# A change to a kernel

A Trainium2 kernel in raw Bass. Each change is traced through the code before it is run; then its result is given, and at the end why.

## The kernel

This version passes the check below. Parts that the changes do not touch are left out, as marked.

~~~python
from contextlib import ExitStack
import numpy as np
import concourse.bass as bass
import concourse.mybir as mybir
P = 128
D = 128
H = 4
C = D // H
RBF = 64
G = 4
R = 8
VR = 1
# ... lines 13 to 27 left out
def at2(i, g, back=0):
    return 2 * i + (g + 3 - back)
def at8(i, k, back=0):
    return 8 * i + (k + 9 - back)
def landed(i, n=1, back=0):
    return (16 * n) * i + (16 * n) * (2 - back)
def start_counts(eng, groups=(), steps=(), dmas=(), n=1):
    for s in groups:
        eng.sem_inc(s, 2)
    for s in steps:
        eng.sem_inc(s, 8)
    for s in dmas:
        eng.sem_inc(s, 16 * n)
def scattered_at(i, n, back=0):
    return (16 * n) * i + (16 * n * (1 - back) + 16)
def first_dma(pool, s, ph, sems):
    for n, sem in enumerate(sems):
        pool.dma_start(ph.sb(f"first{n}", [P, 1])[:], s.eps[:]).then_inc(sem, 16)
def in_rounds(eng, iters, *stages, apart=0):
    lead, lag = max(o for _, o in stages), max(-o for _, o in stages)
    first, last = (lag + 1) // 2, iters - (lead + apart + 1) // 2
    last = max(first, last)
    def one(i, r):
        for stage, o in stages:
            g = (r + o) % 2
            di = (r + o - g) // 2
            if not isinstance(i, int) or 0 <= i + di < iters:
                stage(i + di if di else i, g)
    for n in range(-lead, 2 * first):
        one(n // 2, n % 2)
    if first < last:
        with eng.Fori(first, last) as i:
            one(i, 0)
            one(i, 1)
    for n in range(2 * last, 2 * iters + lag):
        one(n // 2, n % 2)
def now(eng, value):
    return value if isinstance(value, int) else eng.snap(eng.to_reg(value))
class Kept:
    pass
class Phase:
# ... lines 69 to 78 left out
    def two(self, name, shape, dt=F32):
        return [self.sb(f"{name}{g}", shape, dt) for g in range(2)]
    def banks(self):
        return [self.ctx.enter_context(self.nc.psum_tensor(f"{self.name}_bank{j}", [P, G * D], F32)) for j in range(8)]
    def sem(self, name):
        self.sems.append(self.nc.alloc_semaphore(f"{self.name}_{name}"))
        return self.sems[-1]
    def sem2(self, name):
        return [self.sem(f"{name}{g}") for g in range(2)]
def rows4(bank):
    return bank[:].rearrange("p (k d) -> p k d", k=G)
def setup_phase(nc, s, a):
    T, N = s.T, s.N
    with Phase(nc, "setup") as ph:
        loaded, made, mult, moved, calc = (ph.sem(n) for n in ("loaded", "made", "multiplied", "moved", "calc"))
# ... lines 94 to 100 left out
        bank = ph.banks()
# ... lines 102 to 211 left out
def of_block(table, row, s):
    return table[bass.ds(row, s.block), :].rearrange("(p k) d -> p k d", k=R)
def store_block(sp, s, table, rows, ready, stored, i, g):
    row, done = now(sp, dense_row(s, i, g)), now(sp, at2(i, g))
    for sem in ready:
        sp.wait_ge(sem, done)
    if isinstance(i, int) and (i, g) == (s.blocks // 2 - 1, 1):
        sp.wait_ge(stored[0], landed(i))
    sp.dma_start(of_block(table, row, s), rows[g][:]).then_inc(stored[g], 16)
def scales(dve, mv, sd, rs, nb, sd_done, rs_done, nb_done, i, g):
    dve.wait_ge(sd_done, at2(i, g))
    dve.wait_ge(nb_done, at2(i, g, back=2))
# ... lines 224 to 230 stand in the diff
    ins.then_inc(out_done, 1)
def dense0_phase(nc, s, a):
    with Phase(nc, "dense0") as ph:
        xT_bank, Y_bank = ([ph.ctx.enter_context(nc.psum_tensor(f"dense0_{n}{g}", [P, R, D], F32)) for g in range(2)] for n in ("xT_bank", "Y_bank"))
        x_in, xT, Y, x1 = (ph.two(n, [P, R, D]) for n in ("x_in", "xT", "Y", "x1"))
        stats, mv = ph.two("stats", [P, R, 6]), ph.two("mv", [P, R, 2])
        sd, rs, nb = ph.two("sd", [P, R]), ph.two("rs", [P, R]), ph.two("nb", [P, R])
        x_loaded, x1_stored, zeroed = ph.sem2("x_loaded"), ph.sem2("x1_stored"), ph.sem("zeroed")
        transposed, xT_copied, product, Y_done, stat_done, aggr_done, sd_done, rs_done, nb_done, x1_done = (ph.sem(n) for n in (
            "transposed", "xT_copied", "product", "Y_done", "stat_done", "aggr_done", "sd_done", "rs_done", "nb_done", "x1_done"))
        iters = s.blocks // 2
        zero_rows = P * s.zrows
        with nc.Block() as block:
            @block.sync
            def _(sp):
                start_counts(sp, dmas=x_loaded + x1_stored)
                def load(i, g):
                    row, freed = now(sp, dense_row(s, i, g)), now(sp, at2(i, g, back=2))
                    sp.wait_ge(transposed, freed)
                    sp.dma_start(x_in[g][:], of_block(a["x"], row, s)).then_inc(x_loaded[g], 16)
                def store(i, g):
# ... lines 252 to 265 left out
            def _(pe):
# ... lines 267 to 279 left out
                in_rounds(pe, iters, (multiply, 0), (turn, 2))
            @block.scalar
            def _(act):
                start_counts(act, [xT_copied, sd_done, x1_done])
                def copy_turned(i, g):
                    act.wait_ge(transposed, at2(i, g))
                    act.wait_ge(product, at2(i, g, back=2))
                    act.activation(xT[g][:], xT_bank[g][:], ACT.Copy).then_inc(xT_copied, 1)
                def root_of_variance(i, g):
                    act.wait_ge(aggr_done, at2(i, g))
                    act.wait_ge(rs_done, at2(i, g, back=2))
# ... lines 291 to 297 stand in the diff
            def _(dve):
                start_counts(dve, [Y_done, stat_done, aggr_done, rs_done, nb_done])
                def rows(i, g):
                    dve.wait_ge(product, at2(i, g))
                    dve.wait_ge(x1_done, at2(i, g, back=2))
                    dve.tensor_tensor(Y[g][:], Y_bank[g][:], s.br_all[:].rearrange("p (a d) -> p a d", a=1).to_broadcast([P, R, D]), ALU.add).then_inc(Y_done, 1)
                    dve.wait_ge(Y_done, at2(i, g))
                    dve.wait_ge(nb_done, at2(i, g, back=2))
                    rowstats(dve, Y[g], stats[g], mv[g], stat_done, aggr_done, i, g)
                def scale(i, g):
                    dve.wait_ge(x1_done, at2(i, g, back=2))
                    scales(dve, mv[g], sd[g], rs[g], nb[g], sd_done, rs_done, nb_done, i, g)
                in_rounds(dve, iters, (scale, -1), (rows, 0))
def forward_attention_phase(nc, s, a, layer):
    first = layer == 0
    T, iters = s.T, s.T // (2 * G)
    W, hw, table, rows_out, x_src = (W0, C + 1, s.state0, s.root0, a["x"]) if first else (W2, D + 1, s.state2, s.own2, s.x2)
    A = H * hw
    with Phase(nc, f"fwd{layer}") as ph:
        bank = ph.banks()
# ... lines 318 to 320 left out
        st = ph.two("st", [P, G, W])
# ... lines 322 to 335 left out
        max_done, scaled, decayed, acc_done, cut_ready, cleared = (ph.sem(n) for n in ("max_done", "scaled", "decayed", "acc_done", "cut_ready", "cleared"))
# ... lines 337 to 342 left out
        with nc.Block() as block:
            @block.gpsimd
            def _(pool):
                limit = pool.to_reg(s.N - 1)
                with pool.Fori(0, iters) as i:
                    for g in range(2):
                        column, freed, stored, ready = (now(pool, v) for v in (i * (4 * G) + g * 2 * G, at2(i, g, back=2), landed(i, back=1), 2 * i + (g + 1)))
# ... lines 350 to 407 left out
            def _(act):
# ... lines 409 to 431 left out
                def weigh(i, g):
                    weights(i, g)
                    act.wait_ge(exp_done, at2(i, g))
                    for k in range(G):
                        act.wait_ge(values_done, at8(i, g * G + k))
                        for h in range(H):
                            ins = act.activation(wt[g][:, k, 1, h * hw:h * hw + D], bank[2 + k][:, h * D:(h + 1) * D], ACT.Copy,
                                                 scale=wt[g][:, k, 1, (h + 1) * hw - 1:(h + 1) * hw])
# ... lines 440 to 532 left out
def patch_phase(nc, s, table, W, hw):
# ... lines 534 to 537 left out
    with Phase(nc, f"patch{W}") as ph:
        bank = ph.banks()
# ... lines 540 to 543 left out
        head_loaded, loaded, turned, calc, exp_done, joined, stored = (
# ... lines 545 to 608 left out
        with nc.Block() as block:
            @block.gpsimd
            def _(pool):
                pool.indirect_dma_start(flat, bass.IndirectOffsetOnAxis(ap=s.head_row[:], axis=0), head_out[:], None,
# ... lines 613 to 615 left out
                pool.wait_ge(stored, 32)
def backward0_phase(nc, s, a):
    T, iters, hw = s.T, s.T // (2 * G), C + 1
    with Phase(nc, "bwd0") as ph:
        bank = ph.banks()
        st, root, src_rows = ph.two("st", [P, G, W0]), ph.two("root", [P, G, D]), ph.two("src_rows", [P, G, P], I32)
# ... lines 622 to 638 stand in the diff
            return (T - G - g * G) - (2 * G) * i
        with nc.Block() as block:
            @block.sync
            def _(sp):
                start_counts(sp, dmas=edge_loaded + src_loaded)
                start_counts(sp, dmas=loaded, n=2)
                def load(i, g):
                    t, freed = now(sp, first_step(i, g)), now(sp, at2(i, g, back=2))
                    sp.wait_ge(Y_done, freed)
                    sp.dma_start(st[g][:], s.state0[:, bass.ds(t, G), :]).then_inc(loaded[g], 16)
                    sp.dma_start(root[g][:], s.root0[:, bass.ds(t, G), :]).then_inc(loaded[g], 16)
                    sp.wait_ge(equal_done, freed)
                    src_of_steps = a["src_steps"][bass.ds(t, G), :].rearrange("k p -> (k p)").rearrange("(a n) -> a n", a=1)
                    sp.dma_start(src_rows[g][:].rearrange("q k p -> q (k p)"), src_of_steps.to_broadcast([P, G * P])).then_inc(src_loaded[g], 16)
                    sp.wait_ge(hid_done, freed)
                    sp.dma_start(edgeT[g][:], a["edge_steps"][:, bass.ds(t, G), :]).then_inc(edge_loaded[g], 16)
                in_rounds(sp, iters, (load, 0))
            @block.gpsimd
            def _(pool):
# ... lines 658 to 660 left out
                def scatter_late(i, g):
                    t, freed, group, spread_late = (now(pool, v) for v in (first_step(i, g), scattered_at(i, G, back=1), at2(i, g), at8(i, g * G + 1)))
# ... lines 663 to 673 left out
                def scatter(g, pair):
# ... lines 675 to 700 left out
            def _(pe):
# ... lines 702 to 726 left out
                def merge(i, g):
                    pe.wait_ge(msg_done, at2(i, g))
                    pe.wait_ge(equal_done, at2(i, g))
                    pe.wait_ge(merge_copied, at2(i, g, back=1))
                    for k in range(G):
                        other = k ^ 1
                        pe.matmul(bank[6][:, k * D:(k + 1) * D], equal[g][:, k, :], msg[g][:, k, :], start=True, stop=False)
                        ins = pe.matmul(bank[6][:, k * D:(k + 1) * D], cross[g][:, other, :], msg[g][:, other, :], start=False, stop=True)
                    ins.then_inc(merge_done, 1)
# ... lines 736 to 742 stand in the diff
                    act.wait_ge(add_ready, read)
                    act.activation(srcs[g][:], s.src_f[:, bass.ds(t, G)], ACT.Copy)
                    act.activation(to_trash[g][:], s.to_trash[:, bass.ds(t, G)], ACT.Copy).then_inc(srcs_ready, 1)
                def copy_hidden(i, g):
                    act.wait_ge(hid_done, at2(i, g))
                    act.wait_ge(filt_done, at2(i, g, back=2))
                    act.activation(hid[g][:], rows4(bank[2]), ACT.Relu, bias=s.b1[:]).then_inc(hid_copied, 1)
                def root_of_variance(i, g):
# ... lines 751 to 756 stand in the diff
                    act.activation(filt[g][:], rows4(bank[3]), ACT.Copy).then_inc(filt_copied, 1)
                def copy_turned(i, g):
                    act.wait_ge(x1T_done, at2(i, g))
                    act.wait_ge(h_done, at2(i, g, back=2))
                    act.activation(x1T[g][:], rows4(bank[4]), ACT.Copy).then_inc(x1T_copied, 1)
                def copy_merged(i, g):
# ... lines 763 to 772 stand in the diff
                def rows(i, g):
                    t, spread_read = now(dve, first_step(i, g)), now(dve, at8(i, g * G + G - 1, back=2 * G))
                    dve.wait_ge(spread, spread_read)
                    dve.tensor_copy(inner[g][:], s.inner[:, bass.ds(t, G)]).then_inc(meta_ready, 1)
                    dve.wait_ge(loaded[g], landed(i, 2))
# ... lines 778 to 789 stand in the diff
                    dve.wait_ge(src_loaded[g], landed(i))
                    dve.wait_ge(merge_done, at2(i, g, back=2))
                    own = srcs[g][:].rearrange("p (k a) -> p k a", a=1).to_broadcast([P, G, P])
                    dve.tensor_tensor(equal[g][:], src_rows[g][:], own, ALU.is_equal)
                    dve.tensor_tensor(cross[g][:, 0::2, :], src_rows[g][:, 1::2, :], own[:, 0::2, :], ALU.is_equal)
                    dve.tensor_tensor(cross[g][:, 1::2, :], src_rows[g][:, 0::2, :], own[:, 1::2, :], ALU.is_equal).then_inc(equal_done, 1)
                    dve.wait_ge(equal_done, at2(i, g))
                    for k in range(G):
                        dve.tensor_tensor_reduce(out=earlier[g][:, k, :], in0=equal[g][:, k, :], in1=s.lower[:], scale=1.0, scalar=0.0,
                                                 op0=ALU.mult, op1=ALU.add, accum_out=dup[g][:, k:k + 1])
                    dve.tensor_reduce(dup_pair[g][:], cross[g][:, 0::2, :], X, ALU.add).then_inc(dup_done, 1)
                    dve.wait_ge(dup_done, at2(i, g))
                    dve.tensor_tensor(dup[g][:, 0::2], dup[g][:, 0::2], dup_pair[g][:], ALU.add).then_inc(dup_summed, 1)
                    dve.wait_ge(dup_summed, at2(i, g))
                    dve.scalar_tensor_tensor(add_f[g][:], dup[g][:], 1.0, to_trash[g][:], ALU.min, ALU.mult).then_inc(idx_sum, 1)
                def indices(i, g):
# ... lines 806 to 822 stand in the diff
        later = x[g][:, k + 1, :] if k < G - 1 else x[1 - g][:, 0, :]
        dve.wait_ge(cleared, 1)
        if k == G - 1:
            dve.wait_ge(rows_done, group)
            dve.wait_ge(meta_ready, group)
        dve.wait_ge(spread, before[G - 1 - k])
        dve.copy_predicated(x[g][:, k, :], inner[g][:, k:k + 1].to_broadcast([P, D]), later).then_inc(spread, 1)
def norm_rows(dve, act_sd, Y, out, mv, sd, rs, rs_done, out_done, i, g):
    dve.wait_ge(act_sd, at2(i, g))
    dve.reciprocal(rs[:], sd[:]).then_inc(rs_done, 1)
    dve.wait_ge(rs_done, at2(i, g))
    for k in range(G):
        ins = dve.tensor_scalar(out[:, k, :], Y[:, k, :], mv[:, k, 0:1], rs[:, k:k + 1], ALU.subtract, ALU.mult)
    ins.then_inc(out_done, 1)
def dense1_phase(nc, s, a):
    iters = s.blocks // 2
    with Phase(nc, "dense1") as ph:
        xin, agg = ph.two("xin", [P, R, D]), ph.two("agg", [P, R, D])
        Y = [ph.two(f"Y{j}", [P, R, D]) for j in range(3)]
        out = [ph.two(f"out{j}", [P, R, D]) for j in range(3)]
        stats, mv, sd, rs, nb = ([ph.two(f"{n}{j}", [P, R] + w) for j in range(3)] for n, w in (("stats", [6]), ("mv", [2]), ("sd", []), ("rs", []), ("nb", [])))
        loaded, stored = ph.sem2("loaded"), [ph.sem2(f"stored{j}") for j in range(3)]
        Y_done, stat_done, aggr_done, sd_done, rs_done, nb_done, out_done, last_done = ([ph.sem(f"{n}{j}") for j in range(3)] for n in (
            "Y_done", "stat_done", "aggr_done", "sd_done", "rs_done", "nb_done", "out_done", "last_done"))
        tables = (s.x2, s.x3, s.out)
        with nc.Block() as block:
            @block.sync
            def _(sp):
                start_counts(sp, dmas=loaded, n=2)
                start_counts(sp, dmas=stored[0] + stored[1] + stored[2])
                def load(i, g):
                    row, freed = now(sp, dense_row(s, i, g)), now(sp, at2(i, g, back=2))
                    sp.wait_ge(Y_done[0], freed)
                    sp.dma_start(xin[g][:], of_block(s.x1, row, s)).then_inc(loaded[g], 16)
                    sp.dma_start(agg[g][:], of_block(s.agg1, row, s)).then_inc(loaded[g], 16)
                def store(j):
# ... lines 859 to 882 left out
            def _(dve):
                start_counts(dve, [*stat_done, *aggr_done, *rs_done, *nb_done, *last_done])
                def statistics(j):
# ... lines 886 to 890 left out
                def scale(j):
                    def work(i, g):
                        dve.wait_ge(out_done[j], at2(i, g, back=2))
                        scales(dve, mv[j][g], sd[j][g], rs[j][g], nb[j][g], sd_done[j], rs_done[j], nb_done[j], i, g)
                        dve.wait_ge(stored[j][g], landed(i, back=1))
                        if j < 2:
                            dve.wait_ge(Y_done[j + 1], at2(i, g, back=2))
                        for k in range(R - VR, R):
                            ins = dve.tensor_scalar(out[j][g][:, k, :], Y[j][g][:, k, :], mv[j][g][:, k, 0:1], rs[j][g][:, k:k + 1], ALU.subtract, ALU.mult)
                        ins.then_inc(last_done[j], 1)
                    return work
                in_rounds(dve, iters, (scale(0), -1), (scale(1), -3), (scale(2), -5), (statistics(0), 0), (statistics(1), -2), (statistics(2), -4))
            @block.scalar
            def _(act):
                start_counts(act, [*sd_done, *out_done])
                def root_of_variance(j):
# ... lines 907 to 911 left out
                def normalise(j):
                    def work(i, g):
                        act.wait_ge(stored[j][g], landed(i, back=1))
                        if j < 2:
                            act.wait_ge(Y_done[j + 1], at2(i, g, back=2))
                        scale_rows(act, Y[j][g], out[j][g], rs[j][g], nb[j][g], nb_done[j], out_done[j], i, g, rows=R - VR)
                    return work
                act.activation(ph.sb("warm", [P, 1])[:], s.eps[:], ACT.Sqrt)
                in_rounds(act, iters, (normalise(0), -1), (normalise(1), -3), (root_of_variance(0), 0),
                          (normalise(2), -5), (root_of_variance(1), -2), (root_of_variance(2), -4))
def backward2_phase(nc, s, a):
    T, iters, hw = s.T, s.T // (2 * G), D + 1
    with Phase(nc, "bwd2") as ph:
        bank = ph.banks()
# ... lines 926 to 936 stand in the diff
            @block.sync
            def _(sp):
                start_counts(sp, dmas=loaded, n=2)
                def load(i, g):
                    t, freed = now(sp, first_step(i, g)), now(sp, at2(i, g, back=2))
                    sp.wait_ge(part_done, freed)
                    sp.dma_start(st[g][:], s.state2[:, bass.ds(t, G), :]).then_inc(loaded[g], 16)
                    sp.wait_ge(base_done, freed)
                    sp.dma_start(own[g][:], s.own2[:, bass.ds(t, G), :]).then_inc(loaded[g], 16)
                in_rounds(sp, iters, (load, 0))
            @block.gpsimd
            def _(pool):
                limit = pool.to_reg(s.N - 1)
                start_counts(pool, [end_ready, base_done])
                first_dma(pool, s, ph, scattered)
                def add_bias(i, g):
                    pool.wait_ge(loaded[g], landed(i, 2))
                    pool.wait_ge(sum_done, at2(i, g, back=2))
                    pool.tensor_tensor(base[g][:], own[g][:], s.bt_all[:].rearrange("p (a d) -> p a d", a=1).to_broadcast([P, G, D]), ALU.add).then_inc(base_done, 1)
                def scatter(i, g):
                    t, freed, group, ready = (now(pool, v) for v in (first_step(i, g), scattered_at(i, G, back=1), at2(i, g), at8(i, g * G + G - 1)))
                    pool.wait_ge(scattered[g], freed)
                    pool.tensor_copy(end_idx[g][:], s.end_idx[:, bass.ds(t, G)]).then_inc(end_ready, 1)
                    pool.wait_ge(end_ready, 3)
                    pool.wait_ge(end_ready, group)
                    pool.wait_ge(spread, ready)
# ... lines 963 to 969 stand in the diff
            def _(pe):
                start_counts(pe, [sum_done])
                def total(i, g):
                    pe.wait_ge(base_done, at2(i, g))
                    pe.wait_ge(part_done, at2(i, g))
                    pe.wait_ge(rows_done, at2(i, g, back=2))
                    pe.matmul(bank[g][:], s.ident[:], base[g][:], start=True, stop=False)
                    for h in range(H):
                        ins = pe.matmul(bank[g][:], s.ident[:], part[g][:, :, h, :], start=False, stop=(h == H - 1))
                    ins.then_inc(sum_done, 1)
# ... lines 980 to 1002 stand in the diff
                    t, spread_read = now(dve, first_step(i, g)), now(dve, at8(i, g * G + G - 1, back=2 * G))
                    dve.wait_ge(spread, spread_read)
                    dve.tensor_copy(inner[g][:], s.inner[:, bass.ds(t, G)]).then_inc(meta_ready, 1)
                    dve.wait_ge(loaded[g], landed(i, 2))
                    sums = st[g][:, :, 0:H * hw].rearrange("p k (h w) -> p k h w", h=H)
                    dve.reciprocal(inv[g][:], sums[:, :, :, D]).then_inc(inv_done, 1)
                    dve.wait_ge(inv_done, at2(i, g))
                    dve.wait_ge(sum_done, at2(i, g, back=2))
                    for k in range(G):
                        ins = dve.tensor_tensor(part[g][:, k], sums[:, k, :, 0:D], inv[g][:, k, :].rearrange("p (h a) -> p h a", a=1).to_broadcast([P, H, D]), ALU.mult)
# ... lines 1013 to 1026 stand in the diff
        bank = ph.banks()
        xs, xd, xsT, xdT, old = (ph.two(n, [P, G, D]) for n in ("xs", "xd", "xsT", "xdT", "old"))
        idx, same4, st = ph.two("idx", [P, 2 * G], I32), ph.two("same4", [P, G]), ph.two("st", [P, G, W3])
        idx_ready, gathered, own_loaded, st_stored = ph.sem("idx_ready"), ph.sem2("gathered"), ph.sem2("own_loaded"), ph.sem2("st_stored")
        transposed, xT_copied, rows_done, same_ready, decayed, acc_done, cnt_done, cleared = (
            ph.sem(n) for n in ("transposed", "xT_copied", "rows_done", "same_ready", "decayed", "acc_done", "cnt_done", "cleared"))
        with nc.Block() as block:
            @block.gpsimd
            def _(pool):
                limit = pool.to_reg(s.N - 1)
                def gather(i, g):
                    column, freed, ready = (now(pool, v) for v in (i * (4 * G) + g * 2 * G, at2(i, g, back=2), 2 * i + (g + 1)))
# ... lines 1039 to 1047 left out
            def _(sp):
                start_counts(sp, dmas=own_loaded)
                def load(i, g):
                    t, freed = now(sp, i * (2 * G) + g * G), now(sp, at2(i, g, back=2))
                    sp.wait_ge(transposed, freed)
                    sp.dma_start(xd[g][:], s.dst3[:, bass.ds(t, G), :]).then_inc(own_loaded[g], 16)
# ... lines 1054 to 1075 left out
            def _(act):
# ... lines 1077 to 1083 left out
                def store(i, g):
# ... lines 1085 to 1092 left out
            def _(dve):
# ... lines 1094 to 1096 left out
                def sums(i, g):
# ... lines 1098 to 1104 left out
                    for k in range(G):
                        kk = g * G + k
                        prev = st[g][:, k - 1, :] if k else st[1 - g][:, G - 1, :]
                        dve.wait_ge(acc_done, at8(i, kk, back=1))
                        dve.wait_ge(cnt_done, at8(i, kk, back=1))
                        dve.tensor_scalar(old[g][:, k, :], prev[:, 0:D], same4[g][:, k:k + 1], None, ALU.mult).then_inc(decayed, 1)
                        dve.tensor_scalar(st[g][:, k, D:W3], prev[:, D:W3], same4[g][:, k:k + 1], 1.0, ALU.mult, ALU.add).then_inc(cnt_done, 1)
                        dve.wait_ge(decayed, at8(i, kk))
                        dve.scalar_tensor_tensor(st[g][:, k, 0:D], bank[4 + g][:, k * D:(k + 1) * D], 0.0, old[g][:, k, :], ALU.max, ALU.add).then_inc(acc_done, 1)
                in_rounds(dve, iters, (sums, 0))
def backward3_phase(nc, s, a):
    T, iters = s.T, s.T // (2 * G)
    with Phase(nc, "bwd3") as ph:
        bank = ph.banks()
        st, own, inv = ph.two("st", [P, G, W3]), ph.two("own", [P, G, D]), ph.two("inv", [P, G])
# ... lines 1120 to 1139 stand in the diff
                start_counts(pool, [end_ready])
                first_dma(pool, s, ph, scattered)
                def scatter(i, g):
                    t, freed, group = (now(pool, v) for v in (i * (2 * G) + g * G, scattered_at(i, G, back=1), at2(i, g)))
                    pool.wait_ge(scattered[g], freed)
                    pool.tensor_copy(end_idx[g][:], s.end_idx[:, bass.ds(t, G)]).then_inc(end_ready, 1)
                    pool.wait_ge(end_ready, 3)
                    pool.wait_ge(end_ready, group)
                    pool.wait_ge(out_done, group)
                    for k in range(G):
                        pool.indirect_dma_start(s.out, bass.IndirectOffsetOnAxis(ap=end_idx[g][:, k:k + 1], axis=0), out[g][:, k, :], None,
                                                bounds_check=limit, oob_is_err=False).then_inc(scattered[g], 16)
# ... lines 1152 to 1172 left out
            def _(act):
                start_counts(act, [mean_done, meanT_copied, sd_done])
                act.activation(warm[:], s.eps[:], ACT.Sqrt)
                def means(i, g):
                    act.wait_ge(inv_done, at2(i, g))
                    act.wait_ge(meanT_done, at2(i, g, back=2))
                    for k in range(G):
                        ins = act.activation(mean[g][:, k, :], st[g][:, k, 0:D], ACT.Copy, scale=inv[g][:, k:k + 1])
                    ins.then_inc(mean_done, 1)
                def copy_turned(i, g):
                    act.wait_ge(meanT_done, at2(i, g))
                    act.wait_ge(node_done, at2(i, g, back=2))
                    act.activation(meanT[g][:], rows4(bank[g]), ACT.Copy).then_inc(meanT_copied, 1)
                def root_of_variance(i, g):
                    act.wait_ge(aggr_done, at2(i, g))
                    act.wait_ge(rs_done, at2(i, g, back=2))
                    act.activation(sd[g][:], mv[g][:, :, 1], ACT.Sqrt, bias=s.eps[:]).then_inc(sd_done, 1)
                in_rounds(act, iters, (means, 1), (copy_turned, 1), (root_of_variance, 0))
            @block.vector
# ... lines 1192 to 1202 stand in the diff
                    rowstats(dve, Y[g], stats[g], mv[g], stat_done, aggr_done, i, g)
                def normalise(i, g):
                    dve.wait_ge(scattered[g], scattered_at(i, G, back=1))
                    norm_rows(dve, sd_done, Y[g], out[g], mv[g], sd[g], rs[g], rs_done, out_done, i, g)
                in_rounds(dve, iters, (inverses, 1), (normalise, -1), (rows, 0))
def build(nc, a, out):
    N, T = a["x"].shape[0], a["src2"].shape[1]
    s = Kept()
    s.N, s.T, s.block = N, T, P * R
# ... lines 1212 to 1220 left out
    s.x1, s.x2, s.x3 = (table(f"x{j}", (N, D)) for j in (1, 2, 3))
    s.agg1 = table("agg1", (s.agg_rows, D))
    s.state0, s.state2, s.state3 = table("state0", (P, T, W0)), table("state2", (P, T, W2)), table("state3", (P, T, W3))
    s.root0, s.own2, s.dst3 = table("root0", (P, T, D)), table("own2", (P, T, D)), table("dst3", (P, T, D))
# ... lines 1225 to 1237 left out
        [s.inner], [s.end_idx], [s.gather_idx] = sb("inner", [P, T], U32), sb("end_idx", [P, T], I32), sb("gather_idx", [P, 2 * T], I32)
# ... lines 1239 to 1286 left out
~~~

## The check

Each version is built for the chip and then run in the instruction-level simulator with its race detector on. The run must end, and the outputs must be finite and agree with the reference within bounds. A version can fail by a data race, a semaphore race, a deadlock, NaN or inf, wrong values, a read of memory that it has not written, or a refusal by the build. The simulator fills memory that was never written with NaN and refuses most reads of bytes that still belong to an earlier tile.

## Change 1, to the kernel above

~~~diff
--- before.py
+++ after.py
@@ -224,7 +224,7 @@
     dve.reciprocal(rs[:], sd[:]).then_inc(rs_done, 1)
     dve.wait_ge(rs_done, at2(i, g))
     dve.scalar_tensor_tensor(nb[:], mv[:, :, 0], -1.0, rs[:], ALU.mult, ALU.mult).then_inc(nb_done, 1)
-def scale_rows(act, Y, out, rs, nb, nb_done, out_done, i, g, rows=R):
+def scale_rows(act, Y, out, rs, nb, nb_done, out_done, i, g, rows):
     act.wait_ge(nb_done, at2(i, g))
     for k in range(rows):
         ins = act.activation(out[:, k, :], Y[:, k, :], ACT.Identity, scale=rs[:, k:k + 1], bias=nb[:, k:k + 1])
@@ -291,7 +291,7 @@
                     act.activation(sd[g][:], mv[g][:, :, 1], ACT.Sqrt, bias=s.eps[:]).then_inc(sd_done, 1)
                 def normalise(i, g):
                     act.wait_ge(x1_stored[g], landed(i, back=1))
-                    scale_rows(act, Y[g], x1[g], rs[g], nb[g], nb_done, x1_done, i, g)
+                    scale_rows(act, Y[g], x1[g], rs[g], nb[g], nb_done, x1_done, i, g, rows=R)
                 act.activation(ph.sb("warm", [P, 1])[:], s.eps[:], ACT.Sqrt)
                 in_rounds(act, iters, (normalise, -1), (copy_turned, 2), (root_of_variance, 0))
             @block.vector
@@ -622,17 +622,17 @@
         edgeT, hid, filt = ph.two("edgeT", [RBF, G, P]), ph.two("hid", [P, G, P]), ph.two("filt", [P, G, D])
         inv, Y, x1, x1T, msg, merged, equal, cross = ph.two("inv", [P, G, H]), *(
             ph.two(n, [P, G, D]) for n in ("Y", "x1", "x1T", "msg", "merged", "equal", "cross"))
-        stats, mv, sd, rs = ph.two("stats", [P, G, 6]), ph.two("mv", [P, G, 2]), ph.two("sd", [P, G]), ph.two("rs", [P, G])
+        stats, mv, sd, rs, nb = ph.two("stats", [P, G, 6]), ph.two("mv", [P, G, 2]), ph.two("sd", [P, G]), ph.two("rs", [P, G]), ph.two("nb", [P, G])
         earlier, dup, add_f, add_idx = ph.two("earlier", [P, G, D]), ph.two("dup", [P, G]), ph.two("add_f", [P, G]), ph.two("add_idx", [P, G], I32)
         dup_pair, warm = ph.two("dup_pair", [P, G // 2]), ph.sb("warm", [P, 1])
         end_idx, inner, srcs, to_trash = ph.two("end_idx", [P, G], I32), ph.two("inner", [P, G], U32), ph.two("srcs", [P, G]), ph.two("to_trash", [P, G])
         loaded, edge_loaded, src_loaded, x1_stored = (ph.sem2(n) for n in ("loaded", "edge_loaded", "src_loaded", "x1_stored"))
         added, group_before_added = ph.sem("added"), ph.sem("group_before_added")
         names = ("hid_done", "hid_copied", "filt_done", "filt_copied", "x1T_done", "x1T_copied", "h_done",
-                 "merge_done", "merge_copied", "inv_done", "Y_scaled", "Y_done", "stat_done", "aggr_done", "sd_done", "rs_done",
+                 "merge_done", "merge_copied", "inv_done", "Y_scaled", "Y_done", "stat_done", "aggr_done", "sd_done", "rs_done", "nb_done",
                  "rows_done", "msg_done", "equal_done", "dup_done", "dup_summed", "idx_sum", "add_ready", "meta_ready", "srcs_ready", "end_ready")
         (hid_done, hid_copied, filt_done, filt_copied, x1T_done, x1T_copied, h_done,
-         merge_done, merge_copied, inv_done, Y_scaled, Y_done, stat_done, aggr_done, sd_done, rs_done,
+         merge_done, merge_copied, inv_done, Y_scaled, Y_done, stat_done, aggr_done, sd_done, rs_done, nb_done,
          rows_done, msg_done, equal_done, dup_done, dup_summed, idx_sum, add_ready, meta_ready, srcs_ready, end_ready) = (ph.sem(n) for n in names)
         spread, cleared = ph.sem("spread"), ph.sem("cleared")
         def first_step(i, g):
@@ -736,7 +736,7 @@
                 in_rounds(pe, iters, (merge, -1), (turn, 0), (hidden, 1), (project, 0), (filters, 1))
             @block.scalar
             def _(act):
-                start_counts(act, [hid_copied, filt_copied, x1T_copied, merge_copied, sd_done, srcs_ready])
+                start_counts(act, [rows_done, hid_copied, filt_copied, x1T_copied, merge_copied, sd_done, srcs_ready])
                 act.activation(warm[:], s.eps[:], ACT.Sqrt)
                 def columns(i, g):
                     t, read = now(act, first_step(i, g)), now(act, at2(i, g, back=2))
@@ -751,6 +751,10 @@
                     act.wait_ge(aggr_done, at2(i, g))
                     act.wait_ge(rs_done, at2(i, g, back=2))
                     act.activation(sd[g][:], mv[g][:, :, 1], ACT.Sqrt, bias=s.eps[:]).then_inc(sd_done, 1)
+                def normalise(i, g):
+                    act.wait_ge(x1_stored[g], scattered_at(i, G, back=1))
+                    act.wait_ge(x1T_done, at2(i, g, back=2))
+                    scale_rows(act, Y[g], x1[g], rs[g], nb[g], nb_done, rows_done, i, g, rows=G)
                 def copy_filters(i, g):
                     act.wait_ge(filt_done, at2(i, g))
                     act.wait_ge(msg_done, at2(i, g, back=2))
@@ -763,10 +767,10 @@
                     act.wait_ge(merge_done, at2(i, g))
                     act.wait_ge(group_before_added, at2(i, g, back=1))
                     act.activation(merged[g][:], rows4(bank[6]), ACT.Copy).then_inc(merge_copied, 1)
-                in_rounds(act, iters, (copy_merged, -1), (columns, 1), (copy_turned, 0), (copy_hidden, 1), (root_of_variance, 1), (copy_filters, 1))
+                in_rounds(act, iters, (normalise, 0), (copy_merged, -1), (columns, 1), (copy_turned, 0), (copy_hidden, 1), (root_of_variance, 1), (copy_filters, 1))
             @block.vector
             def _(dve):
-                start_counts(dve, [meta_ready, inv_done, Y_scaled, Y_done, stat_done, aggr_done, rs_done, rows_done,
+                start_counts(dve, [meta_ready, inv_done, Y_scaled, Y_done, stat_done, aggr_done, rs_done, nb_done,
                                    msg_done, equal_done, dup_done, dup_summed, idx_sum, add_ready], [spread])
                 dve.memset(x1[1][:], 0.0).then_inc(cleared, 1)
                 dve.wait_ge(cleared, 1)
@@ -778,12 +782,13 @@
                     sums = st[g][:, :, 0:H * hw].rearrange("p k (h w) -> p k h w", h=H)
                     dve.reciprocal(inv[g][:], sums[:, :, :, C]).then_inc(inv_done, 1)
                     dve.wait_ge(inv_done, at2(i, g))
+                    dve.wait_ge(rows_done, at2(i, g, back=2))
                     y4 = Y[g][:].rearrange("p k (h c) -> p k h c", h=H)
                     dve.tensor_tensor(y4, sums[:, :, :, 0:C], inv[g][:].rearrange("p k (h a) -> p k h a", a=1).to_broadcast([P, G, H, C]), ALU.mult).then_inc(Y_scaled, 1)
                     dve.wait_ge(Y_scaled, at2(i, g))
                     dve.tensor_tensor(Y[g][:], Y[g][:], root[g][:], ALU.add).then_inc(Y_done, 1)
                     dve.wait_ge(Y_done, at2(i, g))
-                    dve.wait_ge(sd_done, at2(i, g, back=2))
+                    dve.wait_ge(nb_done, at2(i, g, back=2))
                     rowstats(dve, Y[g], stats[g], mv[g], stat_done, aggr_done, i, g)
                 def targets(i, g):
                     dve.wait_ge(srcs_ready, at2(i, g))
@@ -806,17 +811,17 @@
                     dve.wait_ge(idx_sum, at2(i, g))
                     dve.wait_ge(group_before_added, at2(i, g, back=1))
                     dve.tensor_tensor(add_idx[g][:], add_f[g][:], srcs[g][:], ALU.add).then_inc(add_ready, 1)
-                def normalise(i, g):
-                    dve.wait_ge(x1_stored[g], scattered_at(i, G, back=1))
-                    dve.wait_ge(x1T_done, at2(i, g, back=2))
-                    norm_rows(dve, sd_done, Y[g], x1[g], mv[g], sd[g], rs[g], rs_done, rows_done, i, g)
+                def scale(i, g):
+                    dve.wait_ge(rows_done, at2(i, g, back=2))
+                    scales(dve, mv[g], sd[g], rs[g], nb[g], sd_done, rs_done, nb_done, i, g)
+                def spread_x1(i, g):
                     spread_rows(dve, x1, inner, spread, cleared, rows_done, meta_ready, i, g)
                 def messages(i, g):
                     dve.wait_ge(h_done, at2(i, g))
                     dve.wait_ge(filt_copied, at2(i, g))
                     dve.wait_ge(merge_done, at2(i, g, back=2))
                     dve.tensor_tensor(msg[g][:], rows4(bank[5]), filt[g][:], ALU.mult).then_inc(msg_done, 1)
-                in_rounds(dve, iters, (messages, -1), (normalise, 0), (indices, 0), (rows, 1), (targets, 1))
+                in_rounds(dve, iters, (messages, -1), (scale, 0), (rows, 1), (spread_x1, 0), (indices, 0), (targets, 1))
 def spread_rows(dve, x, inner, spread, cleared, rows_done, meta_ready, i, g):
     group, before = now(dve, at2(i, g)), [now(dve, at8(i, g * G + k, back=1)) for k in range(G)]
     for k in reversed(range(G)):
@@ -926,11 +931,11 @@
         st, own, inv = ph.two("st", [P, G, W2]), ph.two("own", [P, G, D]), ph.two("inv", [P, G, H])
         base = ph.two("base", [P, G, D])
         part, x3, warm = ph.two("part", [P, G, H, D]), ph.two("x3", [P, G, D]), ph.sb("warm", [P, 1])
-        stats, mv, sd, rs = ph.two("stats", [P, G, 6]), ph.two("mv", [P, G, 2]), ph.two("sd", [P, G]), ph.two("rs", [P, G])
+        stats, mv, sd, rs, nb = ph.two("stats", [P, G, 6]), ph.two("mv", [P, G, 2]), ph.two("sd", [P, G]), ph.two("rs", [P, G]), ph.two("nb", [P, G])
         end_idx, inner = ph.two("end_idx", [P, G], I32), ph.two("inner", [P, G], U32)
         loaded, scattered, x3_stored = ph.sem2("loaded"), ph.sem2("scattered"), ph.sem2("x3_stored")
-        inv_done, base_done, part_done, sum_done, stat_done, aggr_done, sd_done, rs_done, rows_done, end_ready, meta_ready, spread, cleared = (ph.sem(n) for n in (
-            "inv_done", "base_done", "part_done", "sum_done", "stat_done", "aggr_done", "sd_done", "rs_done", "rows_done", "end_ready", "meta_ready", "spread", "cleared"))
+        inv_done, base_done, part_done, sum_done, stat_done, aggr_done, sd_done, rs_done, nb_done, rows_done, end_ready, meta_ready, spread, cleared = (ph.sem(n) for n in (
+            "inv_done", "base_done", "part_done", "sum_done", "stat_done", "aggr_done", "sd_done", "rs_done", "nb_done", "rows_done", "end_ready", "meta_ready", "spread", "cleared"))
         def first_step(i, g):
             return (T - G - g * G) - (2 * G) * i
         with nc.Block() as block:
@@ -963,7 +968,7 @@
                     for k in reversed(range(G)):
                         pool.indirect_dma_start(s.x3, bass.IndirectOffsetOnAxis(ap=end_idx[g][:, k:k + 1], axis=0), x3[g][:, k, :], None,
                                                 bounds_check=limit, oob_is_err=False).then_inc(scattered[g], 16)
-                in_rounds(pool, iters, (scatter, -1), (add_bias, 1))
+                in_rounds(pool, iters, (add_bias, 1), (scatter, -1))
                 for g in range(2):
                     pool.wait_ge(scattered[g], scattered_at(iters - 1, G))
             @block.tensor
@@ -980,23 +985,27 @@
                 in_rounds(pe, iters, (total, 0))
             @block.scalar
             def _(act):
-                start_counts(act, [sd_done])
+                start_counts(act, [sd_done, rows_done])
                 start_counts(act, dmas=x3_stored)
                 act.activation(warm[:], s.eps[:], ACT.Sqrt)
                 def root_of_variance(i, g):
                     act.wait_ge(aggr_done, at2(i, g))
                     act.wait_ge(rs_done, at2(i, g, back=2))
                     act.activation(sd[g][:], mv[g][:, :, 1], ACT.Sqrt, bias=s.eps[:]).then_inc(sd_done, 1)
+                def normalise(i, g):
+                    act.wait_ge(scattered[g], scattered_at(i, G, back=1))
+                    act.wait_ge(x3_stored[g], landed(i, back=1))
+                    scale_rows(act, rows4(bank[g]), x3[g], rs[g], nb[g], nb_done, rows_done, i, g, rows=G)
                 def store(i, g):
                     t, ready = now(act, first_step(i, g)), now(act, at8(i, g * G + G - 1))
                     act.wait_ge(spread, ready)
                     act.dma_start(s.dst3[:, bass.ds(t, G), :], x3[g][:]).then_inc(x3_stored[g], 16)
-                in_rounds(act, iters, (store, -1), (root_of_variance, 0))
+                in_rounds(act, iters, (normalise, -1), (root_of_variance, 0), (store, -1))
                 for g in range(2):
                     act.wait_ge(x3_stored[g], landed(iters - 1))
             @block.vector
             def _(dve):
-                start_counts(dve, [meta_ready, inv_done, part_done, stat_done, aggr_done, rs_done, rows_done], [spread])
+                start_counts(dve, [meta_ready, inv_done, part_done, stat_done, aggr_done, rs_done, nb_done], [spread])
                 dve.memset(x3[1][:], 0.0).then_inc(cleared, 1)
                 dve.wait_ge(cleared, 1)
                 def parts(i, g):
@@ -1013,14 +1022,14 @@
                     ins.then_inc(part_done, 1)
                 def statistics(i, g):
                     dve.wait_ge(sum_done, at2(i, g))
-                    dve.wait_ge(sd_done, at2(i, g, back=2))
+                    dve.wait_ge(nb_done, at2(i, g, back=2))
                     rowstats(dve, rows4(bank[g]), stats[g], mv[g], stat_done, aggr_done, i, g)
-                def normalise(i, g):
-                    dve.wait_ge(scattered[g], scattered_at(i, G, back=1))
-                    dve.wait_ge(x3_stored[g], landed(i, back=1))
-                    norm_rows(dve, sd_done, rows4(bank[g]), x3[g], mv[g], sd[g], rs[g], rs_done, rows_done, i, g)
+                def scale(i, g):
+                    dve.wait_ge(rows_done, at2(i, g, back=2))
+                    scales(dve, mv[g], sd[g], rs[g], nb[g], sd_done, rs_done, nb_done, i, g)
+                def spread_x3(i, g):
                     spread_rows(dve, x3, inner, spread, cleared, rows_done, meta_ready, i, g)
-                in_rounds(dve, iters, (normalise, -1), (parts, 1), (statistics, 0))
+                in_rounds(dve, iters, (scale, -1), (parts, 1), (spread_x3, -1), (statistics, 0))
 def forward3_phase(nc, s, a):
     T, iters = s.T, s.T // (2 * G)
     with Phase(nc, "fwd3") as ph:
@@ -1120,20 +1129,22 @@
         mean, meanT, Y, out = (ph.two(n, [P, G, D]) for n in ("mean", "meanT", "Y", "out"))
         stats, mv, sd, rs = ph.two("stats", [P, G, 6]), ph.two("mv", [P, G, 2]), ph.two("sd", [P, G]), ph.two("rs", [P, G])
         end_idx, warm = ph.two("end_idx", [P, G], I32), ph.sb("warm", [P, 1])
-        loaded, scattered = ph.sem2("loaded"), ph.sem2("scattered")
+        loaded, own_loaded, scattered = ph.sem2("loaded"), ph.sem2("own_loaded"), ph.sem2("scattered")
         inv_done, mean_done, meanT_done, meanT_copied, node_done, Y_done, stat_done, aggr_done, sd_done, rs_done, out_done, end_ready = (ph.sem(n) for n in (
             "inv_done", "mean_done", "meanT_done", "meanT_copied", "node_done", "Y_done", "stat_done", "aggr_done", "sd_done", "rs_done", "out_done", "end_ready"))
         with nc.Block() as block:
             @block.sync
             def _(sp):
-                start_counts(sp, dmas=loaded, n=2)
-                def load(i, g):
+                start_counts(sp, dmas=loaded + own_loaded)
+                def load_state(i, g):
                     t, freed = now(sp, i * (2 * G) + g * G), now(sp, at2(i, g, back=2))
                     sp.wait_ge(mean_done, freed)
+                    sp.dma_start(st[g][:], s.state3[:, bass.ds(t, G), :]).then_inc(loaded[g], 16)
+                def load_own(i, g):
+                    t, freed = now(sp, i * (2 * G) + g * G), now(sp, at2(i, g, back=2))
                     sp.wait_ge(Y_done, freed)
-                    sp.dma_start(st[g][:], s.state3[:, bass.ds(t, G), :]).then_inc(loaded[g], 16)
-                    sp.dma_start(own[g][:], s.dst3[:, bass.ds(t, G), :]).then_inc(loaded[g], 16)
-                in_rounds(sp, iters, (load, 0))
+                    sp.dma_start(own[g][:], s.dst3[:, bass.ds(t, G), :]).then_inc(own_loaded[g], 16)
+                in_rounds(sp, iters, (load_state, 1), (load_own, 0))
             @block.gpsimd
             def _(pool):
                 limit = pool.to_reg(s.N - 1)
@@ -1192,11 +1203,12 @@
             def _(dve):
                 start_counts(dve, [inv_done, Y_done, stat_done, aggr_done, rs_done, out_done])
                 def inverses(i, g):
-                    dve.wait_ge(loaded[g], landed(i, 2))
+                    dve.wait_ge(loaded[g], landed(i))
                     dve.wait_ge(mean_done, at2(i, g, back=2))
                     dve.reciprocal(inv[g][:], st[g][:, :, D]).then_inc(inv_done, 1)
                 def rows(i, g):
                     dve.wait_ge(node_done, at2(i, g))
+                    dve.wait_ge(own_loaded[g], landed(i))
                     dve.scalar_tensor_tensor(Y[g][:], rows4(bank[2 + g]), 0.0, own[g][:], ALU.max, ALU.add).then_inc(Y_done, 1)
                     dve.wait_ge(Y_done, at2(i, g))
                     dve.wait_ge(sd_done, at2(i, g, back=2))
~~~

### Trace

1. The diff, in order.
   - `scale_rows`: `rows` loses its default. The dense0 call passes `rows=R`, and dense1 already passes `rows=R - VR`.
   - bwd0 allocation: `nb` [P, G] twice, semaphore `nb_done`.
   - bwd0 ACT: owns `rows_done`, gains `normalise` (reads Y, rs, nb; writes x1), placed first at offset 0.
   - bwd0 DVE: `rows` gains a `rows_done` wait and swaps `sd_done` for `nb_done`. `normalise` is split into `scale` and `spread_x1`. Order becomes messages -1, scale 0, rows 1, spread_x1 0, indices 0, targets 1.
   - bwd2 allocation: `nb`, `nb_done`.
   - bwd2 Pool: `add_bias` moves before `scatter`.
   - bwd2 ACT: `normalise` at -1 reads bank[g] and writes x3; order normalise -1, root 0, store -1.
   - bwd2 DVE: `scale` -1, `parts` 1, `spread_x3` -1, `statistics` 0.
   - bwd3: the load is split into `load_state` (+1, `loaded`) and `load_own` (0, `own_loaded`), with matching waits.

2. `scale_rows` default. Both visible callers outside the new ones pass `rows`, so no call lacks it in the printed lines.

3. bwd0 operands. `scales` writes rs, then waits `rs_done`, then writes nb from mv and rs, with `then_inc(nb_done, 1)`. ACT reads nb after `act.wait_ge(nb_done, at2(i, g))`. ACT Identity takes [P,1] scale and bias in SBUF, as an activation allows. Every nb byte is written before its first read. Growth is 16 data bytes per buffer, so no space sum is called for.

4. bwd0 reuse. With m = 2i+g, `at2` is m+3 and `back=2` is m+1, from a start of 2.
   - Y[g]: `rows`(m) waits `rows_done` for m-2 before writing, so ACT's reads are over.
   - mv[g]: `nb_done` of m-2 closes both `sd` and `nb` readers, because nb depends on sd through rs.
   - rs, nb: `scale` waits `rows_done` of m-2.
   - sd: `root_of_variance` waits `rs_done` of m-2.

5. Can ACT's normalise(m+1) overwrite x1[1-g] while spread(m) still reads `x[1 - g][:, 0, :]`? normalise(m+1) waits `nb_done` of m+1. scale(m+1) is issued in round m+1, and spread(m) in round m on the same strict-FIFO engine. `nb_done` of m+1 is raised by a DVE instruction that comes after spread(m) on that queue, and scale's own rs wait adds another completed DVE instruction. The read is therefore ordered. The memset of x1[1] is covered the same way for m = 1.

6. Does bwd0 have a wait cycle? In round n, DVE issues messages(n-1), scale(n), rows(n+1), spread(n).
   - rows(n+1) waits `spread` at 4(n+1)+4, which from a start of 8 needs groups up to n-1. Those were issued in round n-1.
   - Its `rows_done` wait needs group n-1, from ACT's previous round.
   - spread(n) waits `rows_done`(n), from ACT's first stage of round n, which needs scale(n), already issued.
   - ACT root(n+1) needs rows(n+1), which precedes spread(n).
   
   The visible chain closes. ACT also waits `x1_stored` of group n-2, supplied by Pool code that is left out; that part cannot be settled here.

7. bwd2 PSUM. total(m) waits `rows_done` of m-2 before writing bank[g]. Now ACT makes that increment after reading the bank. DVE's statistics(m) read precedes ACT's read through aggr, sd, rs and nb. The bank has no concurrent readers by this chain.

8. bwd2 x3. normalise(m+1) writes x3[1-g] after `nb_done`(m+1). scale(m+1) is in DVE round m+2, after spread(m) in round m+1. `x3_stored` and `scattered` waits moved with the write. No overwrite there.

9. bwd2 DVE order. Round r issues scale(r-1), parts(r+1), spread_x3(r-1), statistics(r). In `parts`:
   `spread_read = now(dve, at8(i, g * G + G - 1, back=2 * G))`, then `dve.wait_ge(spread, spread_read)`. Which spread does that demand, and has it been issued?
   - `at8(i, k, back)` is 8i+k+9-back. With k = 4g+3 and back = 8 the value is 4m+4.
   - `spread` starts at 8 through `[spread]` as `steps` in `start_counts`.
   - Round -1: parts(0) waits 4, passes.
   - Round 0: parts(1) waits 8, passes. statistics(0) follows.
   - Round 1: scale(0) waits `sd_done` 3, which ACT root(0) supplies. Then parts(2), that is (i=1, g=0), waits 8+3+9-8 = 12. `spread` is still 8. The four increments come only from `spread_rows` of group 0, in `spread_x3`(0), which is the next stage of the same round on the same DVE queue.
   
   DVE therefore waits for increments that only its own later instructions make.

10. Can another source raise `spread` in bwd2? The copy inside `spread_rows` is the sole incrementer in the printed code, and its only caller in this phase is `spread_x3`. ACT's store(0) and Pool's scatter(0) merely wait on it. The in-order DVE queue cannot skip the wait.

11. Does group 2 exist? `one` runs `stage` when `0 <= i + di < iters`; for round 1 and offset 1, g = 0 and di = 1, so it needs iters ≥ 2, that is T ≥ 16. T itself is not printed, but the phase has a `Fori` steady state meant for many groups. A middle trip has the same demand: parts(r+1) always needs spread through r-1. The old order put `spread_rows` inside `normalise`, ahead of `parts`, so the wait was met then. bwd0 differs because its spread is at offset 0, one group further on.

12. Remaining places.
   - Pool's add_bias(r+1) before scatter(r-1) waits `sum_done` of r-1, from PE's previous round, whose inputs were ready; no cycle.
   - bwd3: `landed(i)` with n=1 matches one DMA per slot and a start of 16. st is freed by `mean_done` and own by `Y_done`, each waited by its own load. load_state(r+1) waits `mean_done` of r-1, and ACT's means run one round ahead; load_own(r) waits `Y_done` of r-2. Both are met by earlier work.

13. Weighing. bwd0's ACT wait on hidden Pool work is only an open point. The bwd2 stall is certain on every schedule once the third group exists: DVE stops at `spread >= 12` with 8, then ACT, Pool, PE and SP stop behind it. No data race or wrong value is visible before that. The forecast is a hang in the bwd2 phase.

Verdict before the run: it deadlocks (chance of passing: 3 in 100).

### Result

The version deadlocked.

~~~text
DeadlockException: Deadlock detected!
simulate(): machine quiescent with 7 timeline(s) still parked — deadlock:
  Core 0: DVE waits for an instruction of its own.
  The program has branches, so an instruction said to be still to come may never run.
  Core 0: DVE is stuck at I-6234 (TensorCopy, kernel.py:1014): bwd2_spread (Sem118) is 8 and must be >= 12. DVE I-6247 (CopyPredicated, kernel.py:834) would add 1, but comes 9 instructions after this wait, on the same engine; 23 more instructions would add to it.
  Core 0: ACT is stuck at I-6073 (EventSemaphore, just before kernel.py:994): bwd2_aggr_done (Sem111) is 3 and must be >= 4. DVE I-6268 (BNStatsAggregate, kernel.py:206) would add 1, but comes 25 instructions after I-6234, where DVE is stuck; 4 more instructions would add to it.
  Core 0: PL is stuck at I-5864 (DMACopy, kernel.py:969): bwd2_spread (Sem118) is 8 and must be >= 12. DVE I-6247 (CopyPredicated, kernel.py:834) would add 1, but comes 9 instructions after I-6234, where DVE is stuck; 23 more instructions would add to it.
  Core 0: SP is stuck at I-7927 (FusedRegOps, just before kernel.py:948): bwd2_part_done (Sem108) is 4 and must be >= 5. DVE I-6242 (TensorTensor, kernel.py:1021) would add 1, but comes 6 instructions after I-6234, where DVE is stuck; 3 more instructions would add to it.
  Core 0: PE is stuck at I-6034 (RegisterAlu, just before kernel.py:981): bwd2_part_done (Sem108) is 4 and must be >= 5. DVE I-6242 (TensorTensor, kernel.py:1021) would add 1, but comes 6 instructions after I-6234, where DVE is stuck; 3 more instructions would add to it.
~~~

## Trying a fix

Step 9 found it: DVE's I-6234 needs `bwd2_spread` 12, holds 8, and I-6247 comes later on DVE. Only the `inner` copy needs that wait. Moving both into `spread_x3` removes the cycle and keeps `parts` ahead of it, overlapping ACT's `normalise`; reordering the stages would lose that.

~~~diff
--- before.py
+++ after.py
@@ -1010,7 +1010,4 @@
                 dve.wait_ge(cleared, 1)
                 def parts(i, g):
-                    t, spread_read = now(dve, first_step(i, g)), now(dve, at8(i, g * G + G - 1, back=2 * G))
-                    dve.wait_ge(spread, spread_read)
-                    dve.tensor_copy(inner[g][:], s.inner[:, bass.ds(t, G)]).then_inc(meta_ready, 1)
                     dve.wait_ge(loaded[g], landed(i, 2))
                     sums = st[g][:, :, 0:H * hw].rearrange("p k (h w) -> p k h w", h=H)
@@ -1029,4 +1026,7 @@
                     scales(dve, mv[g], sd[g], rs[g], nb[g], sd_done, rs_done, nb_done, i, g)
                 def spread_x3(i, g):
+                    t, spread_read = now(dve, first_step(i, g)), now(dve, at8(i, g * G + G - 1, back=2 * G))
+                    dve.wait_ge(spread, spread_read)
+                    dve.tensor_copy(inner[g][:], s.inner[:, bass.ds(t, G)]).then_inc(meta_ready, 1)
                     spread_rows(dve, x3, inner, spread, cleared, rows_done, meta_ready, i, g)
                 in_rounds(dve, iters, (scale, -1), (parts, 1), (spread_x3, -1), (statistics, 0))
~~~

For group m the moved wait asks for 4m+4, which groups through m-2 supplied in earlier rounds; `meta_ready` still reaches m+3 before `spread_rows` waits for it. `parts` loses an ordering, but `loaded` follows `part_done` of m-2, which protects `inv`, and `sum_done` protects `part`. The main risk is a fault in the later phases, above all the split loads of bwd3, that the deadlock hid; their printed counts agree. Chance of passing: 87 in 100.

The patched version passed the check.

The run confirms that the wait and the `inner` copy work at the head of `spread_x3`, and the check found no later fault behind the deadlock, bwd3's split loads included; the patched version was not run on a chip. The patch cures the fault and keeps the stage order of the change. It gives up only the early `inner` copy, which now follows `parts`. The printed code shows no other place to mend, since bwd0 spreads one group further on.

## Why change 1 failed

The code decides the case: a wait that precedes its only increments on one in-order queue is never met. Before the change `normalise` contained `spread_rows` and stood before `parts`, so the groups that the wait asks for had been spread by the time DVE reached it. The Trainium skill's PSUM page calls VectorE's queue strict FIFO, so a chip would hang too (not run).

The trace in hindsight. The forecast was right. Step 9 decided it, with the values that the message prints. Step 10 rightly found no other incrementer, and step 11 that the third group needs only T ≥ 16.

The other counts fit as well: `part_done` at 4 means groups 0 and 1 were done, and `aggr_done` at 3 means group 0's statistics were done. Step 6 left bwd0 open because the Pool code is left out; reaching bwd2 shows that bwd0 did not hang in this run. T is not printed, so step 11 inferred more than two groups from the `Fori` steady state, and the message confirms a third. Step 12's view of bwd3 was not reached in the failing run; the patched version ran through it and passed. The trace named no second fault, and the patched version showed none.

To carry over. When a stage is split and its parts are reordered in a software pipeline on one in-order queue, compute for each wait which group's increment it needs. If that same queue makes the increment, check that the stage making it is issued before the wait, from the first round where the starting count no longer covers it. If another queue makes it, follow that queue's own waits back and check that none needs something issued after the first wait.
